# A change to a kernel

A Trainium2 kernel in Tile. Each change is traced through the code before it is run; then its result is given, and at the end why.

## The inputs

From the reference program:

~~~python
kernel_name = 'mk_gps_d1_gnn_r8_d37a01'
~~~

The reference program's inputs, by name, type and shape:

~~~text
x: float32 [6250, 256]
src: int32 [100000]
dst: int32 [100000]
L0_gnn_W_w: float32 [256, 256]
L0_gnn_W_b: float32 [256]
L0_gnn_a_w: float32 [512]
L0_gnn_a_b: float32 [1]
L0_mix_Wq: float32 [256, 256]
L0_mix_Wkv: float32 [512, 256]
L0_mix_Wproj: float32 [256, 256]
L0_mix_bproj: float32 [256]
L0_ffn_router_w: float32 [8, 256]
L0_ffn_w1: float32 [8, 256, 256]
L0_ffn_b1: float32 [8, 256]
L0_ffn_w2: float32 [8, 256, 256]
L0_ffn_b2: float32 [8, 256]
~~~

## The kernel

This version passes the check below. Parts that the changes do not touch are left out, as marked.

~~~python
import struct
from contextlib import ExitStack
import concourse.bass as bass
import concourse.tile as tile
from concourse import mybir
from concourse.masks import make_identity
from concourse._compat import with_exitstack
F32 = mybir.dt.float32
F16 = mybir.dt.float16
BF16 = mybir.dt.bfloat16
I32 = mybir.dt.int32
I16 = mybir.dt.int16
# ... lines 13 to 15 left out
AX = mybir.AxisListType
PSUM = bass.MemoryType.PSUM
DRAM = bass.MemoryType.DRAM
P = 128
N = 6250
D = 256
E = 100000
H = 8
NX = 8
NT = (N + P - 1) // P
NP = NT * P
CH = 17
CAP = CH * P
SLOTS = P * 1024
KB = 0x3C000000
PADSRC = 7000
# ... lines 32 to 42 stand in the diff
    nc = tc.nc
    V, S, G, T, SP = nc.vector, nc.scalar, nc.gpsimd, nc.tensor, nc.sync
    cpool = ctx.enter_context(tc.tile_pool(name="const", bufs=1))
    dpool = ctx.enter_context(tc.tile_pool(name="dram", bufs=1, space=DRAM))
    def const(shape, dt, name):
        return cpool.tile(shape, dt, name=name, tag=name)
# ... lines 49 to 54 stand in the diff
    ident16 = const([P, P], F16, "ident16")
    V.tensor_copy(ident16, ident)
    ones = const([P, P], F32, "ones")
    V.memset(ones, 1.0)
    ones16 = const([P, P], F16, "ones16")
    V.memset(ones16, 1.0)
    mhalf = const([P, GR], F32, "mhalf")
    V.memset(mhalf, -0.5)
    iota_sc = const([P, P, CH], F16, "iota_sc")
    G.iota(iota_sc, pattern=[[1, P], [0, CH]], base=0, channel_multiplier=0,
           allow_small_or_imprecise_dtypes=True)
    nid = const([P, NT], F32, "nid")
    G.iota(nid, pattern=[[P, NT]], base=0, channel_multiplier=1,
           allow_small_or_imprecise_dtypes=True)
    frd = const([P, NT, 2], F32, "frd")
    frm = const([P, NT, 4], BF16, "frm")
    st_i = const([1, NT + 1], I32, "st_i")
    shift = const([P, 1], F32, "shift")
    w1h = const([P, 2, NX, D], F16, "w1h")
    w1l = const([P, 2, NX, D], F16, "w1l")
    w2h = const([P, 2, NX, D], F16, "w2h")
    w2l = const([P, 2, NX, D], F16, "w2l")
    rwh = const([P, 2, NX], F16, "rwh")
    rwl = const([P, 2, NX], F16, "rwl")
    b1t = const([P, 2, NX], F32, "b1t")
    b2s = const([P, GR, D], F16, "b2s")
    c3s = [const([P, GR, 4, NX], F16, f"c3_{i}") for i in range(2)]
    def split(hi, lo, v):
# ... lines 83 to 167 stand in the diff
                SP.dma_start(out=xt[:, :n, :],
                             in_=x[full[0] * P:(full[0] + n) * P, :].rearrange("(n p) d -> p n d", p=P))
# ... lines 170 to 325 stand in the diff
            G.iota(ip, pattern=[[0, 1]], base=0, channel_multiplier=1)
            for c in range(7):
                V.tensor_scalar(sgi[:, c:c + 1], ip, c, 3, op0=ALU.logical_shift_right, op1=ALU.bitwise_and)
            V.tensor_scalar(sgi[:, 7:8], ip, 1, None, op0=ALU.bitwise_and)
            V.tensor_copy(sg[:, 0:8], sgi)
            V.tensor_scalar(sg[:, 0:7], sg[:, 0:7], -1.5, None, op0=ALU.add)
            V.tensor_tensor(sg[:, 0:7], sg[:, 0:7], sg[:, 0:7], op=ALU.mult)
            V.tensor_scalar(sg[:, 0:7], sg[:, 0:7], 1.0, None, op0=ALU.is_gt)
            V.tensor_scalar(sg[:, 0:7], sg[:, 0:7], 2.0, -1.0, op0=ALU.mult, op1=ALU.add)
            V.tensor_scalar(sg[:, 8:9], sg[:, 7:8], -2.0, 1.0, op0=ALU.mult, op1=ALU.add)
# ... lines 336 to 362 stand in the diff
                    neg(cur.rearrange("p (g s) -> p g s", s=4 * b)[:, :, b:3 * b])
                elif k == 10:
                    neg(cur[:, :512], sg[:, 8:9])
                    neg(cur[:, 512:], sg[:, 9:10])
                else:
# ... lines 368 to 387 stand in the diff
            V.tensor_scalar(s32, cur.bitcast(I32), 13, 0x1FFF, op0=ALU.logical_shift_right, op1=ALU.bitwise_and)
# ... lines 389 to 423 stand in the diff
    nid_e = const([P, NX], F32, "nid_e")
    G.iota(nid_e, pattern=[[1, NX]], base=0, channel_multiplier=0, allow_small_or_imprecise_dtypes=True)
    def row(v):
        return v.unsqueeze(1).to_broadcast([P, P, CH])
    A = {}
    M = {}
    def keys(t):
        a = A[t] = {}
        reg = SP.value_load(st_i[0:1, t:t + 1], min_val=0, max_val=E)
        key = mp.tile([P, CH], I32, name="key", bufs=3)
        SP.dma_start(out=key, in_=keys_d[bass.ds(reg, CAP)].rearrange("(p c) -> p c", p=P))
        a["srow"] = mp.tile([P, CAP], I16, name="srow", bufs=3)
        SP.dma_start(out=a["srow"], in_=srcs_d[bass.ds(reg, CAP)].partition_broadcast(P))
        a["key"] = key
    def rest(t):
        a = A[t]
        a["x2"] = mp.tile([P, D], F32, name="x2", bufs=4)
        SP.dma_start(out=a["x2"], in_=x2p_d[t // GR][(t % GR) * P:(t % GR + 1) * P, :])
    def index(t):
        a = A[t]
        a["di"] = mp.tile([P, CH], I32, name="di", bufs=3)
        V.tensor_scalar(a["di"], a["key"], 0x1FFF, None, op0=ALU.bitwise_and)
        si = mp.tile([P, CH], I32, name="si", bufs=2)
        V.tensor_scalar(si, a["key"], 13, 0x1FFF, op0=ALU.logical_shift_right, op1=ALU.bitwise_and)
        a["sl"] = mp.tile([P, CH], F16, name="sl", bufs=4)
        V.tensor_scalar(a["sl"], si, float(-t * P), None, op0=ALU.add)
    def gather(t):
        a = A[t]
        a["g32"] = gp.tile([P, CH, RF], F32, name="gt")
        a["gt"] = a["g32"].bitcast(F16)
        a["fd"] = a["g32"][:, :, P + 1]
        for c in range(CH):
            if c == 5 and ok(t - 3):
                power(t - 3)
            G.indirect_dma_start(out=a["g32"][:, c, :], out_offset=None, in_=table[:, :],
                                 in_offset=bass.IndirectOffsetOnAxis(ap=a["di"][:, c:c + 1], axis=0))
    def power(t):
        a = A[t]
        G.tensor_tensor(a["rs"], a["rs"], mhalf[:, 0:1], op=ALU.pow)
    def one_hot(t):
# ... lines 464 to 467 left out
        a["st"] = mp.tile([P, CAP], BF16, name="st")
        V.tensor_scalar(a["st"], a["srow"], nid[:, t:t + 1], None, op0=ALU.is_equal)
        tick()
    def seg_max(t):
        a = A[t]
        fp = mp.tile([P, CH], F16, name="fp")
        V.tensor_scalar(fp, a["fd"], shift, None, op0=ALU.add)
        tick()
        mm = mp.tile([P, P, CH], F16, name="mm", bufs=1)
        V.tensor_tensor(mm, a["oh"], row(fp), op=ALU.mult)
# ... lines 478 to 514 left out
        V.scalar_tensor_tensor(z, z, 0.2, z, op0=ALU.mult, op1=ALU.max)
# ... lines 516 to 519 left out
    def weight(t):
        a = A[t]
        wh = mp.tile([P, CH], F16, name="wh")
# ... lines 523 to 543 left out
    def head(t):
# ... lines 545 to 550 left out
        a["mv"] = mp.tile([P, 2], F32, name="mv2")
        bst = mp.tile([P, 6], F32, name="bst2")
        x2 = a["x2"]
# ... lines 554 to 565 left out
    def norm(t):
# ... lines 567 to 573 left out
        x2, rs = a["x2"], a["rs"]
        nm = mp.tile([P, 1], F32, name="nm2")
        r1 = mp.tile([P, 1], F32, name="r12")
        V.scalar_tensor_tensor(nm, a["mv"][:, 0:1], -1.0, rs, op0=ALU.mult, op1=ALU.mult)
        yield
        V.tensor_scalar(r1, rs, 1.0, None, op0=ALU.add)
        yield
        tt = mp.tile([P, D], F32, name="tt")
        cat = mp.tile([P, 2, D], F16, name="cat2")
        S.activation(cat[:, 0, :], x2, AF.Identity, scale=rs, bias=nm)
        S.activation(tt, x2, AF.Identity, scale=rs, bias=nm)
# ... lines 585 to 590 left out
        SP.dma_start(out=m["tT"][:, :, i * P:(i + 1) * P], in_=cat.rearrange("p a d -> p (a d)"), transpose=True)
# ... lines 592 to 598 left out
        for kc in range(2):
# ... lines 600 to 623 left out
    def combine(b):
# ... lines 625 to 653 left out
        c3 = m["c3"] = c3s[b % 2]
# ... lines 655 to 666 left out
    def bias2(b):
        m = M[b]
        n = m["n"]
        for i in range(0, n, 2):
            k = min(2, n - i)
            pb = ps1.tile([P, 2, D], F32, name="pb", tag="py", bufs=3)
# ... lines 673 to 676 left out
    def ffn1(u, fs):
        w = u["w"]
        for f in fs:
# ... lines 680 to 695 left out
            u["hs"].append((h32, h16))
    def split_h(u, f):
        w = u["w"]
        h32, h16 = u["hs"][f]
        l16 = mp.tile([P, GR * P], F16, name="l16", bufs=4)
        V.tensor_tensor(l16[:, :w], h32[:, :w], h16[:, :w], op=ALU.subtract)
        tick()
        u["ls"].append(l16)
    def ffn2(u, lo, hi):
        hs, ls = u["hs"], u["ls"]
        for b, e, i, o in u["rows"][lo:hi]:
            m = M[b]
            c = slice(o, o + P)
            py = ps1.tile([P, D], F32, name="py", tag="py", bufs=3)
            k = 0
            for f in range(2):
                for h_, w in ((hs[f][1], w2h), (ls[f], w2h), (hs[f][1], w2l)):
                    T.matmul(py, h_[:, c], w[:, f, e, :], start=(k == 0), stop=(k == 5))
                    k += 1
            acc = m["acc"]
            V.scalar_tensor_tensor(acc[:, i, :], py, m["cw"][:, i, e:e + 1], acc[:, i, :], op0=ALU.mult, op1=ALU.add)
            tick()
            if e == NX - 1:
                t = BATCH[b][i]
                r = rows_of(t)
                SP.dma_start(out=out[t * P:t * P + r, :], in_=acc[:r, i, :])
    def take():
        if not units:
            return None
        u = dict(parts=[], rows=[], w=0, hs=[], ls=[])
        while units and u["w"] + M[units[0][0]]["n"] * P <= GR * P:
            b, e = units.pop(0)
            n = M[b]["n"]
            u["parts"].append((b, e, u["w"]))
            u["rows"] += [(b, e, i, u["w"] + i * P) for i in range(n)]
# ... lines 731 to 735 left out
    for n in sizes:
        t0 = sum(len(q) for q in BATCH)
        BATCH.append(list(range(t0, t0 + n)))
        for i in range(n):
            where[t0 + i] = (len(BATCH) - 1, i)
    assert sum(sizes) == NT
    units = []
    chains = []
    def tick(k=1):
        for _ in range(k):
            for c in list(chains):
                if next(c, "end") == "end":
                    chains.remove(c)
# ... lines 749 to 756 stand in the diff
        keys(2)
        index(0)
        index(1)
        gather(0)
        one_hot(0)
        pend = full = picked = ready = None
        s_ = 0
        while True:
            s_ += 1
            t = s_ - 1
            g = s_ - 2
            h = s_ - 3
            if h > NT and not units and pend is None and full is None and picked is None and ready is None:
                break
            if ok(s_ + 2):
                keys(s_ + 2)
            if ok(t):
                rest(t)
            if ok(s_):
                gather(s_)
            elif ok(h):
                power(h)
            if ready is not None:
                units += [(ready, e) for e in range(NX)]
# ... lines 781 to 783 left out
            up = pend
            if ok(s_ + 1):
                index(s_ + 1)
            if ok(g):
                aggregate(g)
            if picked is not None:
                chains.append(combine(picked))
            if full is not None:
                chains.append(choose(full))
            if ok(t):
                seg_max(t)
            if up:
                split_h(up, 0)
                split_h(up, 1)
            if ok(g):
                hd = head(g)
                next(hd)
                chains.append(hd)
            if ua:
                ffn1(ua, [0])
            if ok(t):
# ... lines 805 to 848 left out
def kernel(**inputs):
# ... lines 850 to 856 left out
    for name in _INS:
        a = _np.ascontiguousarray(inputs[name])
        arrays[f"in_{name}_dram"] = a
        args.append(nc.dram_tensor(f"in_{name}_dram", a.shape, _mybir.dt.from_np(a.dtype), kind="ExternalInput").ap())
    for i, (shape, dtype) in enumerate(_OUTS):
        dt = _mybir.dt.from_np(_np.dtype(dtype))
        args.append(nc.dram_tensor(f"out_{i}_dram", shape, dt, kind="ExternalOutput").ap())
# ... lines 864 to 868 left out
~~~

## The check

Each version is built for the chip and then run in the instruction-level simulator with its race detector on. The run must end, and the outputs must be finite and agree with the reference within bounds. A version can fail by a data race, a semaphore race, a deadlock, NaN or inf, wrong values, a read of memory that it has not written, or a refusal by the build. The simulator fills memory that was never written with NaN and refuses most reads of bytes that still belong to an earlier tile. Tile gives a tile its slot at its first write; tiles of one tag take their slots in the order in which the code first writes them, while other ready work may be reordered; a deadlock over slots is found when the kernel is built.

## Change 1, to the kernel above

~~~diff
--- before.py
+++ after.py
@@ -32,11 +32,14 @@
 RW = 516
 RF = RW // 2
 GR = 4
+SHARE, SWAP = 0.55, 2.5
 TILE_GROUPS = [list(range(g, min(g + GR, NT))) for g in range(0, NT, GR)]
 def bits_to_float(b):
     return struct.unpack("<f", struct.pack("<I", b))[0]
 def rows_of(t):
     return min(P, N - t * P)
+def ok(t):
+    return 0 <= t < NT
 @with_exitstack
 def gps_kernel(ctx: ExitStack, tc: tile.TileContext, x, src, dst, W_w, W_b, a_w, a_b,
                Wq, Wkv, Wproj, bproj, router_w, w1, b1, w2, b2, out):
@@ -49,6 +52,7 @@
     table = dpool.tile([NP, RF], F32, name="table")
     keys_d = dpool.tile([SLOTS], I32, name="keys_d")
     srcs_d = dpool.tile([SLOTS], I16, name="srcs_d")
+    q_d = [dpool.tile([len(g) * P, D], F32, name=f"q_d{i}") for i, g in enumerate(TILE_GROUPS)]
     x2p_d = [dpool.tile([len(g) * P, D], F32, name=f"x2p_d{i}") for i, g in enumerate(TILE_GROUPS)]
     ident = const([P, P], F32, "ident")
     make_identity(nc, ident)
@@ -83,85 +87,22 @@
         S.copy(hi, v)
         V.tensor_tensor(lo, v, hi, op=ALU.subtract)
     with ExitStack() as pro:
+        pro.enter_context(tc.manual_schedule())
         wp = pro.enter_context(tc.tile_pool(name="pro", bufs=1))
         rp = pro.enter_context(tc.tile_pool(name="prot", bufs=2))
-        srt_ps = pro.enter_context(tc.tile_pool(name="srtp", bufs=1, space=PSUM))
         pps = pro.enter_context(tc.tile_pool(name="pps", bufs=1, space=PSUM))
         sI = wp.tile([125, 800], I32, name="sI")
         SP.dma_start(out=sI, in_=src.rearrange("(p c) -> p c", p=125))
         dI = wp.tile([125, 800], I32, name="dI")
         S.dma_start(out=dI, in_=dst.rearrange("(p c) -> p c", p=125))
         K0 = wp.tile([P, 1024], F32, name="K0")
-        G.memset(K0, bits_to_float(KB | (PADSRC << 13)))
+        V.memset(K0, bits_to_float(KB | (PADSRC << 13)))
         V.tensor_scalar(sI, sI, 13, KB, op0=ALU.logical_shift_left, op1=ALU.bitwise_or)
         V.tensor_tensor(K0[:125, :800].bitcast(I32), sI, dI, op=ALU.bitwise_or)
-        def load_T(dst_h, dst_l, w, rows):
-            for r in range(0, rows, P):
-                wt = rp.tile([P, D], F32, name="wt", tag="xn")
-                SP.dma_start(out=wt, in_=w[r:r + P, :])
-                for kc in range(2):
-                    p = pps.tile([P, 512], F32, name="p_wt", tag="xt")
-                    T.transpose(p[:, :P], wt[:, kc * P:(kc + 1) * P], ident)
-                    if dst_l is None:
-                        S.copy(dst_h[:, kc, r:r + P], p[:, :P])
-                    else:
-                        split(dst_h[:, kc, r:r + P], dst_l[:, kc, r:r + P], p[:, :P])
-        NW = D + 2
-        weh = wp.tile([P, 2, NW], F16, name="weh")
-        wel = wp.tile([P, 2, NW], F16, name="wel")
-        we = wp.tile([P, 2, NW], F32, name="we")
-        SP.dma_start(out=we[:, :, :D], in_=W_w.rearrange("(k p) o -> p k o", p=P))
-        acol = wp.tile([P, 4], F32, name="acol")
-        with nc.allow_non_contiguous_dma(reason="a_w by column"):
-            SP.dma_start(out=acol, in_=a_w.rearrange("(j p) -> p j", p=P))
-        wwt = wp.tile([P, 2, D], F32, name="wwt")
-        load_T_tmp = wwt
-        for r in range(2):
-            for kc in range(2):
-                p = pps.tile([P, 512], F32, name="p_wt", tag="xt")
-                T.transpose(p[:, :P], we[:, r, kc * P:(kc + 1) * P], ident)
-                S.copy(load_T_tmp[:, kc, r * P:(r + 1) * P], p[:, :P])
-        for r in range(2):
-            p = pps.tile([P, 512], F32, name="p_wt", tag="xt")
-            for kc in range(2):
-                T.matmul(p[:, :2], wwt[:, kc, r * P:(r + 1) * P], acol[:, kc::2],
-                         start=(kc == 0), stop=(kc == 1))
-            S.copy(we[:, r, D:], p[:, :2])
-        split(weh, wel, we)
-        be = wp.tile([1, NW], F32, name="be")
-        SP.dma_start(out=be[:, :D], in_=W_b[None, :])
-        bcol = wp.tile([P, 2], F32, name="bcol")
-        ab = wp.tile([1, 1], F32, name="ab")
-        with nc.allow_non_contiguous_dma(reason="bias by column"):
-            SP.dma_start(out=bcol, in_=W_b.rearrange("(k p) -> p k", p=P))
-            SP.dma_start(out=ab, in_=a_b[None, :])
-        p = pps.tile([P, 512], F32, name="p_wt", tag="xt")
-        for kc in range(2):
-            T.matmul(p[0:1, :2], bcol[:, kc:kc + 1], acol[:, kc::2], start=(kc == 0), stop=(kc == 1))
-        S.copy(be[:, D:], p[0:1, :2])
-        V.tensor_tensor(be[:, D + 1:], be[:, D + 1:], ab, op=ALU.add)
-        def bias_rows(b, w, name):
-            hl = wp.tile([1, 2, w], F16, name=name + "1")
-            split(hl[:, 0, :], hl[:, 1, :], b)
-            two = wp.tile([2, w], F16, name=name)
-            SP.dma_start(out=two[0:1, :], in_=hl[:, 0, :])
-            SP.dma_start(out=two[1:2, :], in_=hl[:, 1, :])
-            return two
-        be2 = bias_rows(be, NW, "be2")
-        wkvh = wp.tile([P, 2, 2 * D], F16, name="wkvh")
-        wkvl = wp.tile([P, 2, 2 * D], F16, name="wkvl")
-        load_T(wkvh, wkvl, Wkv, 2 * D)
-        wqh = wp.tile([P, 2, D], F16, name="wqh")
-        wql = wp.tile([P, 2, D], F16, name="wql")
-        load_T(wqh, wql, Wq, D)
-        wpt = wp.tile([P, 2, D], F32, name="wpt")
-        load_T(wpt, None, Wproj, D)
-        bp = wp.tile([1, D], F32, name="bp")
-        SP.dma_start(out=bp, in_=bproj[None, :])
-        bp2 = bias_rows(bp, D, "bp2")
-        xT = wp.tile([P, 4, NP], F16, name="xT")
-        def load_x(g):
-            xt = rp.tile([P, GR, D], F32, name="xt", tag="big")
+        xts = {}
+        def load_x(gi):
+            g = TILE_GROUPS[gi]
+            xt = xts[gi] = rp.tile([P, GR, D], F32, name="xt", bufs=3)
             full = [t for t in g if rows_of(t) == P]
             if full:
                 n = len(full)
@@ -170,156 +111,358 @@
             for i, t in enumerate(g):
                 r = rows_of(t)
                 if r < P:
-                    G.memset(xt[:, i, :], 0.0)
+                    V.memset(xt[:, i, :], 0.0)
                     SP.dma_start(out=xt[:r, i, :], in_=x[t * P:t * P + r, :])
-            return xt
+        def scratch(name):
+            return pps.tile([P, 512], F32, name=name, tag="kq", bufs=2)
+        def load_T(parts, w, rows):
+            for r in range(0, rows, P):
+                wt = rp.tile([P, D], F32, name="wt")
+                SP.dma_start(out=wt, in_=w[r:r + P, :])
+                p = scratch("p_wt")
+                for kc in range(2):
+                    T.transpose(p[:, kc * P:(kc + 1) * P], wt[:, kc * P:(kc + 1) * P], ident)
+                pv = p[:, :2 * P].rearrange("p (k r) -> p k r", k=2)
+                d = parts(r)
+                if len(d) == 1:
+                    S.copy(d[0], pv)
+                else:
+                    split(d[0], d[1], pv)
+        NW = D + 2
+        weh = wp.tile([P, 2, NW], F16, name="weh")
+        wel = wp.tile([P, 2, NW], F16, name="wel")
+        kqh = wp.tile([P, 2, 2 * D], F16, name="kqh")
+        kql = wp.tile([P, 2, 2 * D], F16, name="kql")
+        wvh = wp.tile([P, 2, D], F16, name="wvh")
+        wvl = wp.tile([P, 2, D], F16, name="wvl")
+        wpt = wp.tile([P, 2, D], F32, name="wpt")
+        def bias_rows(b, w, name):
+            hl = wp.tile([1, 2, w], F16, name=name + "1")
+            split(hl[:, 0, :], hl[:, 1, :], b)
+            two = wp.tile([2, w], F16, name=name)
+            SP.dma_start(out=two[0:1, :], in_=hl[:, 0, :])
+            SP.dma_start(out=two[1:2, :], in_=hl[:, 1, :])
+            return two
+        load_x(0)
+        we = wp.tile([P, 2, NW], F32, name="we")
+        SP.dma_start(out=we[:, :, :D], in_=W_w.rearrange("(k p) o -> p k o", p=P))
+        acol = wp.tile([P, 4], F32, name="acol")
+        bcol = wp.tile([P, 2], F32, name="bcol")
+        ab = wp.tile([1, 1], F32, name="ab")
+        be = wp.tile([1, NW], F32, name="be")
+        bp = wp.tile([1, D], F32, name="bp")
+        with nc.allow_non_contiguous_dma(reason="vectors by column"):
+            SP.dma_start(out=acol, in_=a_w.rearrange("(j p) -> p j", p=P))
+            SP.dma_start(out=bcol, in_=W_b.rearrange("(k p) -> p k", p=P))
+            SP.dma_start(out=ab, in_=a_b[None, :])
+        SP.dma_start(out=be[:, :D], in_=W_b[None, :])
+        SP.dma_start(out=bp, in_=bproj[None, :])
+        load_x(1)
+        W = {}
+        def weights():
+            wwt = wp.tile([P, 2, D], F32, name="wwt")
+            for r in range(2):
+                p = scratch("p_wt")
+                for kc in range(2):
+                    T.transpose(p[:, kc * P:(kc + 1) * P], we[:, r, kc * P:(kc + 1) * P], ident)
+                S.copy(wwt[:, :, r * P:(r + 1) * P], p[:, :2 * P].rearrange("p (k r) -> p k r", k=2))
+            p = scratch("p_wt")
+            for r in range(2):
+                for kc in range(2):
+                    T.matmul(p[:, 2 * r:2 * r + 2], wwt[:, kc, r * P:(r + 1) * P], acol[:, kc::2],
+                             start=(r == 0 and kc == 0), stop=False)
+            for kc in range(2):
+                T.matmul(p[0:1, 8:10], bcol[:, kc:kc + 1], acol[:, kc::2], start=False, stop=(kc == 1))
+            S.copy(we[:, :, D:], p[:, 0:4].rearrange("p (r c) -> p r c", r=2))
+            S.copy(be[:, D:], p[0:1, 8:10])
+            split(weh, wel, we)
+            yield .6
+            V.tensor_tensor(be[:, D + 1:], be[:, D + 1:], ab, op=ALU.add)
+            W["be2"] = bias_rows(be, NW, "be2")
+            yield .5
+            load_T(lambda r: (kqh[:, :, r:r + P], kql[:, :, r:r + P]), Wkv[0:D, :], D)
+            yield .7
+            load_T(lambda r: (kqh[:, :, D + r:D + r + P], kql[:, :, D + r:D + r + P]), Wq, D)
+            yield .7
+            load_T(lambda r: (wvh[:, :, r:r + P], wvl[:, :, r:r + P]), Wkv[D:2 * D, :], D)
+            yield .7
+            load_T(lambda r: (wpt[:, :, r:r + P],), Wproj, D)
+            W["bp2"] = bias_rows(bp, D, "bp2")
+            yield .3
         def mm3(ps, lh, w_h, w_l, last):
             k = 0
             for kc in range(2):
                 for a, b in ((lh[kc], w_h), (lh[2 + kc], w_h), (lh[kc], w_l)):
                     T.matmul(ps, a, b[:, kc, :], start=(k == 0), stop=(k == 5 and last))
                     k += 1
-        def elu_exp(ps):
-            neg_ = rp.tile([P, D], F32, name="eneg")
-            S.activation(neg_, ps, AF.Relu, scale=-1.0)
-            e_ = rp.tile([P, D], F32, name="eexp")
+        ctx_ps = pps.tile([P, 512], F32, name="ctx_ps")
+        XS, XN, XP = {}, {}, {}
+        RT = {}
+        def stats(t):
+            gi, i = divmod(t, GR)
+            if i == 0:
+                XS[gi] = [rp.tile([P, GR, 2], F32, name="bmv", bufs=3), rp.tile([P, GR], F32, name="rstd", bufs=3),
+                          rp.tile([P, GR], F32, name="nmr", bufs=3)]
+            mv, rstd, nmr = XS[gi]
+            st = rp.tile([P, 6], F32, name="bst")
+            V.bn_stats(st, xts[gi][:, i, :])
+            V.bn_aggr(mv[:, i, :], st)
+            n = len(TILE_GROUPS[gi])
+            if i == n - 1:
+                G.tensor_scalar(rstd[:, :n], mv[:, :n, 1], 1e-5, None, op0=ALU.add)
+                G.tensor_tensor(rstd[:, :n], rstd[:, :n], mhalf[:, :n], op=ALU.pow)
+                G.tensor_tensor(nmr[:, :n], mv[:, :n, 0], rstd[:, :n], op=ALU.mult)
+                G.tensor_scalar(nmr[:, :n], nmr[:, :n], -1.0, None, op0=ALU.mult)
+        def norm_x(t):
+            gi, i = divmod(t, GR)
+            mv, rstd, nmr = XS[gi]
+            xi = xts[gi][:, i, :]
+            xn = rp.tile([P, D], F32, name="xn")
+            cat = rp.tile([P, 2, D], F16, name="cat")
+            S.activation(cat[:, 0, :], xi, AF.Identity, scale=rstd[:, i:i + 1], bias=nmr[:, i:i + 1])
+            S.activation(xn, xi, AF.Identity, scale=rstd[:, i:i + 1], bias=nmr[:, i:i + 1])
+            G.tensor_tensor(cat[:, 1, :], xn, cat[:, 0, :], op=ALU.subtract)
+            xT = XN[t] = rp.tile([P, 4, P], F16, name="xT", bufs=4)
+            SP.dma_start(out=xT, in_=cat.rearrange("p a d -> p (a d)"), transpose=True)
+        def products(t):
+            lh = [XN[t][:, j, :] for j in range(4)]
+            pw = pps.tile([P, 512], F32, name="p_wh", tag="wh", bufs=2)
+            mm3(pw[:, :NW], lh, weh, wel, False)
+            T.matmul(pw[:, :NW], ones16[0:2, :], W["be2"], start=False, stop=True)
+            pk = pps.tile([P, 512], F32, name="p_kq", tag="kq", bufs=2)
+            mm3(pk, lh, kqh, kql, True)
+            pv = pps.tile([P, D], F32, name="p_v", tag="v")
+            mm3(pv, lh, wvh, wvl, True)
+            XP[t] = (pw, pk, pv)
+            del XN[t]
+        def evacuate(t):
+            gi, i = divmod(t, GR)
+            pw, pk, pv = XP.pop(t)
+            if i == 0:
+                RT[gi] = rp.tile([P, GR, RF], F32, name="rt32")
+            rt32 = RT[gi]
+            rt = rt32.bitcast(F16)
+            neg_ = rp.tile([P, 2 * D], F32, name="eneg")
+            S.activation(neg_, pk, AF.Relu, scale=-1.0)
+            v1 = rp.tile([P, D], F32, name="v1", bufs=3)
+            S.copy(v1, pv)
+            e_ = rp.tile([P, 2 * D], F32, name="eexp")
             S.activation(e_, neg_, AF.Exp, scale=-1.0)
-            return e_
-        ctx_ps = pps.tile([P, 512], F32, name="ctx_ps", tag="ctx")
-        def project(g):
-            xt = load_x(g)
+            w32 = rp.tile([P, D], F32, name="w32")
+            S.copy(rt[:, i, :D], pw[:, :D])
+            S.copy(w32, pw[:, :D])
+            S.copy(frd[:, t, :], pw[:, D:NW])
+            G.tensor_tensor(rt[:, i, D + 4:RW], w32, rt[:, i, :D], op=ALU.subtract)
+            kq = rp.tile([P, 2 * D], F32, name="kq1", bufs=3)
+            V.scalar_tensor_tensor(kq, pk, 0.0, e_, op0=ALU.max, op1=ALU.add)
+            SP.dma_start(out=q_d[gi][i * P:(i + 1) * P, :], in_=kq[:, D:])
+            XP[t] = (kq, v1)
+            g = TILE_GROUPS[gi]
             n = len(g)
-            st = rp.tile([P, GR, 6], F32, name="bst")
-            mv = rp.tile([P, GR, 2], F32, name="bmv")
-            rstd = rp.tile([P, GR], F32, name="rstd")
-            nmr = rp.tile([P, GR], F32, name="nmr")
-            for i in range(n):
-                V.bn_stats(st[:, i, :], xt[:, i, :])
-                V.bn_aggr(mv[:, i, :], st[:, i, :])
-            G.tensor_scalar(rstd[:, :n], mv[:, :n, 1], 1e-5, None, op0=ALU.add)
-            G.tensor_tensor(rstd[:, :n], rstd[:, :n], mhalf[:, :n], op=ALU.pow)
-            G.tensor_tensor(nmr[:, :n], mv[:, :n, 0], rstd[:, :n], op=ALU.mult)
-            G.tensor_scalar(nmr[:, :n], nmr[:, :n], -1.0, None, op0=ALU.mult)
-            rt32 = rp.tile([P, GR, RF], F32, name="rt32")
-            rt = rt32.bitcast(F16)
-            G.memset(rt[:, :, D:D + 2], 1.0)
-            for i, t in enumerate(g):
-                c0 = t * P
-                r = rows_of(t)
-                xn = rp.tile([P, D], F32, name="xn", tag="xn")
-                S.activation(xn, xt[:, i, :], AF.Identity, scale=rstd[:, i:i + 1], bias=nmr[:, i:i + 1])
-                cat = rp.tile([P, 2, D], F16, name="cat", tag="cat")
-                S.activation(cat[:, 0, :], xt[:, i, :], AF.Identity, scale=rstd[:, i:i + 1], bias=nmr[:, i:i + 1])
-                G.tensor_tensor(cat[:, 1, :], xn, cat[:, 0, :], op=ALU.subtract)
-                SP.dma_start(out=xT[:, :, c0:c0 + P], in_=cat.rearrange("p a d -> p (a d)"), transpose=True)
-                lh = [xT[:, j, c0:c0 + P] for j in range(4)]
-                pw = pps.tile([P, 512], F32, name="p_wh", tag="wh")
-                mm3(pw[:, :NW], lh, weh, wel, False)
-                T.matmul(pw[:, :NW], ones16[0:2, :], be2, start=False, stop=True)
-                w32 = rp.tile([P, NW], F32, name="w32")
-                S.copy(w32, pw[:, :NW])
-                S.copy(rt[:, i, :D], pw[:, :D])
-                G.tensor_tensor(rt[:, i, D + 4:RW], w32[:, :D], rt[:, i, :D], op=ALU.subtract)
-                G.tensor_copy(frd[:, t, :], w32[:, D:])
-                G.tensor_copy(rt32[:, i, P + 1:P + 2], w32[:, D:D + 1])
-                pk = pps.tile([P, 512], F32, name="p_kv", tag="kv")
-                mm3(pk, lh, wkvh, wkvl, True)
-                ek = elu_exp(pk[:, :D])
-                k1 = rp.tile([P, D], F32, name="k1", tag="k1")
-                V.scalar_tensor_tensor(k1, pk[:, :D], 0.0, ek, op0=ALU.max, op1=ALU.add)
-                v1 = rp.tile([P, D], F32, name="v1", tag="v1")
-                S.copy(v1, pk[:, D:])
-                for hh in range(2):
-                    cs = slice(hh * P, (hh + 1) * P)
-                    T.matmul(ctx_ps[:, cs], v1[:r, cs], k1[:r, cs], start=(t == 0 and hh == 0), stop=False)
-                T.matmul(ctx_ps[:, 2 * P:2 * P + D], ones[:r, :], k1[:r, :], start=False, stop=(t == NT - 1))
-            SP.dma_start(out=table[g[0] * P:(g[0] + n) * P, :].rearrange("(n p) w -> p n w", p=P),
-                         in_=rt32[:, :n, :])
-        for g in TILE_GROUPS:
-            project(g)
-        for dh, dl, w in ((w1h, w1l, w1), (w2h, w2l, w2)):
-            for e in range(0, NX, 2):
-                ws = rp.tile([P, 2, 2, D], F32, name="ws", tag="big")
+            if i == n - 1:
+                V.memset(rt[:, :, D:D + 2], 1.0)
+                V.tensor_copy(rt32[:, :n, P + 1], frd[:, g[0]:g[0] + n, 0])
+                SP.dma_start(out=table[g[0] * P:(g[0] + n) * P, :].rearrange("(n p) w -> p n w", p=P),
+                             in_=rt32[:, :n, :])
+        def context(t):
+            kq, v1 = XP.pop(t)
+            r = rows_of(t)
+            for hh in range(2):
+                cs = slice(hh * P, (hh + 1) * P)
+                T.matmul(ctx_ps[:, cs], v1[:r, cs], kq[:r, cs], start=(t == 0 and hh == 0), stop=False)
+                T.matmul(ctx_ps[:, 2 * P + hh:2 * P + hh + 1], kq[:r, cs], ones[:r, 0:1], start=False,
+                         stop=(t == NT - 1 and hh == 1))
+        def experts():
+            for dh, dl, w in ((w1h, w1l, w1), (w2h, w2l, w2)):
+                for e in range(0, NX, 2):
+                    ws = rp.tile([P, 2, 2, D], F32, name="ws")
+                    for kc in range(2):
+                        SP.dma_start(out=ws[:, kc, :, :],
+                                     in_=w[e:e + 2, kc * P:(kc + 1) * P, :].rearrange("e p f -> p e f"))
+                    yield
+                    S.copy(dh[:, :, e:e + 2, :], ws)
+                    G.tensor_tensor(dl[:, :, e:e + 2, :], ws, dh[:, :, e:e + 2, :], op=ALU.subtract)
+                    yield
+        def small_weights():
+            rws = wp.tile([NX, D], F32, name="rws")
+            SP.dma_start(out=rws, in_=router_w)
+            with nc.allow_non_contiguous_dma(reason="b1 by column"):
                 for kc in range(2):
-                    SP.dma_start(out=ws[:, kc, :, :], in_=w[e:e + 2, kc * P:(kc + 1) * P, :].rearrange("e p f -> p e f"))
-                G.tensor_copy(dh[:, :, e:e + 2, :], ws)
-                G.tensor_tensor(dl[:, :, e:e + 2, :], ws, dh[:, :, e:e + 2, :], op=ALU.subtract)
-        rws = wp.tile([NX, D], F32, name="rws")
-        SP.dma_start(out=rws, in_=router_w)
-        for kc in range(2):
-            p = pps.tile([P, 512], F32, name="p_wt", tag="xt")
-            T.transpose(p[:, :NX], rws[:, kc * P:(kc + 1) * P], ident[:NX, :NX])
-            split(rwh[:, kc, :], rwl[:, kc, :], p[:, :NX])
-        with nc.allow_non_contiguous_dma(reason="b1 by column"):
+                    SP.dma_start(out=b1t[:, kc, :], in_=b1[:, kc * P:(kc + 1) * P].rearrange("e p -> p e"))
+            b2f = wp.tile([3 * NX, D], F32, name="b2f")
+            for j in range(3):
+                SP.dma_start(out=b2f[j * NX:(j + 1) * NX, :], in_=b2)
+            V.memset(b2s, 0.0)
+            for c3 in c3s:
+                V.memset(c3, 0.0)
+            yield 0.
+            p = scratch("p_wt")
             for kc in range(2):
-                SP.dma_start(out=b1t[:, kc, :], in_=b1[:, kc * P:(kc + 1) * P].rearrange("e p -> p e"))
-        b2f = wp.tile([3 * NX, D], F32, name="b2f")
-        for j in range(3):
-            SP.dma_start(out=b2f[j * NX:(j + 1) * NX, :], in_=b2)
-        b2h = wp.tile([3 * NX, D], F16, name="b2h")
-        S.copy(b2h, b2f)
-        b2l = wp.tile([3 * NX, D], F16, name="b2l")
-        V.tensor_tensor(b2l, b2f, b2h, op=ALU.subtract)
-        G.memset(b2s, 0.0)
-        for c3 in c3s:
-            G.memset(c3, 0.0)
-        for i in range(GR):
-            SP.dma_start(out=b2s[32 * i:32 * i + 2 * NX, i, :], in_=b2h[0:2 * NX, :])
-            SP.dma_start(out=b2s[32 * i + 2 * NX:32 * i + 3 * NX, i, :], in_=b2l[2 * NX:, :])
+                T.transpose(p[:, kc * NX:(kc + 1) * NX], rws[:, kc * P:(kc + 1) * P], ident[:NX, :NX])
+            split(rwh, rwl, p[:, :2 * NX].rearrange("p (k e) -> p k e", k=2))
+            b2h = wp.tile([3 * NX, D], F16, name="b2h")
+            S.copy(b2h, b2f)
+            b2l = wp.tile([3 * NX, D], F16, name="b2l")
+            V.tensor_tensor(b2l, b2f, b2h, op=ALU.subtract)
+            for i in range(GR):
+                SP.dma_start(out=b2s[32 * i:32 * i + 2 * NX, i, :], in_=b2h[0:2 * NX, :])
+                SP.dma_start(out=b2s[32 * i + 2 * NX:32 * i + 3 * NX, i, :], in_=b2l[2 * NX:, :])
+            yield .5
         ksum = wp.tile([P, D], F32, name="ksum")
-        S.copy(ksum, ctx_ps[:, 2 * P:])
-        rks = wp.tile([P, D], F32, name="rks")
-        V.tensor_scalar(rks, ksum, 1e-30, None, op0=ALU.max)
-        V.reciprocal(rks, rks)
-        ctxT = wp.tile([P, 2, P], F32, name="ctxT")
-        G.memset(ctxT, 0.0)
-        for hh in range(2):
-            for j in range(4):
-                b = slice(j * 32, (j + 1) * 32)
-                c = slice(hh * P + j * 32, hh * P + (j + 1) * 32)
-                V.tensor_tensor(ctxT[b, hh, b], ctx_ps[b, c], rks[b, c], op=ALU.mult)
         mph = wp.tile([P, 2, D], F16, name="mph")
         mpl = wp.tile([P, 2, D], F16, name="mpl")
-        for hh in range(2):
-            p = pps.tile([P, 512], F32, name="p_wt", tag="xt")
-            T.matmul(p[:, :D], ctxT[:, hh, :], wpt[:, hh, :], start=True, stop=True)
-            split(mph[:, hh, :], mpl[:, hh, :], p[:, :D])
-        def mix(gi, g):
-            n = len(g)
-            xt = load_x(g)
-            x2 = rp.tile([P, GR, D], F32, name="x2s")
-            den = rp.tile([P, GR, H], F32, name="den")
-            qks = []
-            for i, t in enumerate(g):
-                c0 = t * P
-                pq = pps.tile([P, 512], F32, name="p_q", tag="kv")
-                mm3(pq[:, :D], [xT[:, j, c0:c0 + P] for j in range(4)], wqh, wql, True)
-                eq = elu_exp(pq[:, :D])
-                q1 = rp.tile([P, D], F32, name="q1", tag="xn")
-                V.scalar_tensor_tensor(q1, pq[:, :D], 0.0, eq, op0=ALU.max, op1=ALU.add)
-                qk = rp.tile([P, D], F32, name="qk", bufs=GR)
-                G.tensor_tensor(qk, q1, ksum, op=ALU.mult)
-                V.tensor_reduce(den[:, i, :], qk.rearrange("p (h d) -> p h d", h=H), axis=AX.X, op=ALU.add)
-                qks.append(qk)
-            V.tensor_scalar(den[:, :n, :], den[:, :n, :], 1e-6, None, op0=ALU.max)
-            V.reciprocal(den[:, :n, :], den[:, :n, :])
-            for i, t in enumerate(g):
-                q2 = rp.tile([P, D], F32, name="q2", tag="k1")
-                G.tensor_tensor(q2.rearrange("p (h d) -> p h d", h=H), qks[i].rearrange("p (h d) -> p h d", h=H),
-                                den[:, i, :].unsqueeze(2).to_broadcast([P, H, D // H]), op=ALU.mult)
-                cat = rp.tile([P, 2, D], F16, name="cat", tag="cat")
-                S.copy(cat[:, 0, :], q2)
-                G.tensor_tensor(cat[:, 1, :], q2, cat[:, 0, :], op=ALU.subtract)
-                qT = rp.tile([P, 4, P], F16, name="qT")
-                SP.dma_start(out=qT, in_=cat.rearrange("p a d -> p (a d)"), transpose=True)
-                po = pps.tile([P, 512], F32, name="p_o", tag="wh")
-                mm3(po[:, :D], [qT[:, j, :] for j in range(4)], mph, mpl, False)
-                T.matmul(po[:, :D], ones16[0:2, :], bp2, start=False, stop=True)
-                V.tensor_tensor(x2[:, i, :], po[:, :D], xt[:, i, :], op=ALU.add)
-            SP.dma_start(out=x2p_d[gi].rearrange("(n p) d -> p n d", p=P), in_=x2[:, :n, :])
-        for gi, g in enumerate(TILE_GROUPS):
-            mix(gi, g)
-        with tc.high_priority():
+        def fold():
+            kc4 = wp.tile([P, 4], F32, name="kc4")
+            S.copy(kc4[:, 0:2], ctx_ps[:, 2 * P:2 * P + 2])
+            V.tensor_scalar(kc4[:, 2:4], kc4[:, 0:2], 1e-30, None, op0=ALU.max)
+            V.reciprocal(kc4[:, 2:4], kc4[:, 2:4])
+            kb = wp.tile([P, 4, P], F32, name="kb")
+            V.tensor_copy(kb, kc4.unsqueeze(2).to_broadcast([P, 4, P]))
+            p = scratch("p_ks")
+            for j in range(4):
+                T.matmul(p[:, j * P:(j + 1) * P], kb[:, j, :], ident, start=(j == 0), stop=(j == 3))
+            S.copy(ksum, p[:, :D])
+            rks = wp.tile([P, D], F32, name="rks")
+            S.copy(rks, p[:, D:])
+            ctxT = wp.tile([P, 2, P], F32, name="ctxT")
+            V.memset(ctxT, 0.0)
+            for hh in range(2):
+                for j in range(4):
+                    b = slice(j * 32, (j + 1) * 32)
+                    c = slice(hh * P + j * 32, hh * P + (j + 1) * 32)
+                    V.tensor_tensor(ctxT[b, hh, b], ctx_ps[b, c], rks[b, c], op=ALU.mult)
+            p = scratch("p_mp")
+            for hh in range(2):
+                T.matmul(p[:, hh * D:(hh + 1) * D], ctxT[:, hh, :], wpt[:, hh, :], start=(hh == 0), stop=(hh == 1))
+            split(mph, mpl, p.rearrange("p (h d) -> p h d", h=2))
+        QG, QK, QT, PO = {}, {}, {}, {}
+        def load_q(gi):
+            load_x(gi)
+            n = len(TILE_GROUPS[gi])
+            QG[gi] = rp.tile([P, GR, D], F32, name="qg", bufs=3)
+            SP.dma_start(out=QG[gi][:, :n, :], in_=q_d[gi].rearrange("(n p) d -> p n d", p=P))
+        def scale_q(t):
+            gi, i = divmod(t, GR)
+            qk = QG[gi][:, i, :]
+            G.tensor_tensor(qk, qk, ksum, op=ALU.mult)
+        def den_q(t):
+            gi, i = divmod(t, GR)
+            qk = QG[gi][:, i, :]
+            den = rp.tile([P, H], F32, name="den")
+            V.tensor_reduce(den, qk.rearrange("p (h d) -> p h d", h=H), axis=AX.X, op=ALU.add)
+            V.tensor_scalar(den, den, 1e-6, None, op0=ALU.max)
+            V.reciprocal(den, den)
+            q2 = rp.tile([P, D], F32, name="q2")
+            G.tensor_tensor(q2.rearrange("p (h d) -> p h d", h=H), qk.rearrange("p (h d) -> p h d", h=H),
+                            den.unsqueeze(2).to_broadcast([P, H, D // H]), op=ALU.mult)
+            cat = rp.tile([P, 2, D], F16, name="cat")
+            S.copy(cat[:, 0, :], q2)
+            G.tensor_tensor(cat[:, 1, :], q2, cat[:, 0, :], op=ALU.subtract)
+            qT = QT[t] = rp.tile([P, 4, P], F16, name="qT", bufs=4)
+            SP.dma_start(out=qT, in_=cat.rearrange("p a d -> p (a d)"), transpose=True)
+        def out_q(t):
+            qT = QT.pop(t)
+            po = PO[t] = pps.tile([P, 512], F32, name="p_o", tag="wh", bufs=2)
+            mm3(po[:, :D], [qT[:, j, :] for j in range(4)], mph, mpl, False)
+            T.matmul(po[:, :D], ones16[0:2, :], W["bp2"], start=False, stop=True)
+        def add_q(t):
+            gi, i = divmod(t, GR)
+            xt = xts[gi]
+            V.tensor_tensor(xt[:, i, :], PO.pop(t)[:, :D], xt[:, i, :], op=ALU.add)
+            n = len(TILE_GROUPS[gi])
+            if i == n - 1:
+                SP.dma_start(out=x2p_d[gi].rearrange("(n p) d -> p n d", p=P), in_=xt[:, :n, :])
+        cnt = wp.tile([P, NT + 1], F32, name="cnt")
+        negb = wp.tile([P, NT + 1], F32, name="negb")
+        for t in range(NT + 1):
+            G.memset(negb[:, t:t + 1], -bits_to_float(KB | (t * P << 13)) if t == 0 else
+                     -bits_to_float((KB | (t * P << 13)) - 1))
+        V.memset(cnt[:, 0:1], 800.0)
+        def count(t):
+            sgn = rp.tile([P, 800], BF16, name="sgn", bufs=1)
+            S.activation(sgn[:125], K0[:125, :800], AF.Sign, bias=negb[:125, t:t + 1], scale=1.0,
+                         accum_out=cnt[:125, t:t + 1])
+        def starts():
+            cps = scratch("cps")
+            T.matmul(cps[0:1, :NT + 1], ones[:125, 0:1], cnt[:125, :], start=True, stop=True)
+            V.tensor_scalar(st_i, cps[0:1, :NT + 1], -0.5, 0.5 * E, op0=ALU.mult, op1=ALU.add)
+        def pieces():
+            V.tensor_copy(frm[:, :, 0], frd[:, :, 1])
+            fra = wp.tile([P, NT], F32, name="fra")
+            V.tensor_tensor(fra, frd[:, :, 1], frm[:, :, 0], op=ALU.subtract)
+            V.tensor_copy(frm[:, :, 1], fra)
+            V.tensor_tensor(fra, fra, frm[:, :, 1], op=ALU.subtract)
+            V.tensor_copy(frm[:, :, 2], fra)
+            mn = wp.tile([P, 1], F32, name="mn")
+            V.tensor_reduce(mn, frd[:, :, 0], axis=AX.X, op=ALU.min)
+            p = scratch("p_mn")
+            T.transpose(p[0:1, :P], mn, ident)
+            mn1 = wp.tile([1, 1], F32, name="mn1")
+            V.tensor_reduce(mn1, p[0:1, :P], axis=AX.X, op=ALU.min)
+            V.tensor_scalar(mn1, mn1, -1.0, 1.0, op0=ALU.mult, op1=ALU.add)
+            p = scratch("p_sh")
+            T.matmul(p[:, 0:1], ones[0:1, :], mn1, start=True, stop=True)
+            V.tensor_copy(shift, p[:, 0:1])
+        def background():
+            yield from weights()
+            ex = experts()
+            for t in range(8):
+                stats(t)
+                yield .4
+            for t in range(4):
+                norm_x(t)
+                yield .1
+            load_x(2)
+            for r in range(-1, NT + 1):
+                if ok(r):
+                    evacuate(r)
+                    yield .65
+                if ok(r + 1):
+                    products(r + 1)
+                if ok(r + 4) and r + 4 >= 4:
+                    norm_x(r + 4)
+                if ok(r + 8) and r + 8 >= 8:
+                    stats(r + 8)
+                    yield .45
+                if ok(r - 1):
+                    context(r - 1)
+                if (r + 4) % GR == GR - 1 and (r + 4) // GR + 2 < len(TILE_GROUPS) and r + 4 >= 4:
+                    load_x((r + 4) // GR + 2)
+                if r % 3 == 1:
+                    next(ex, None)
+            fold()
+            yield 1.5
+            load_q(0)
+            load_q(1)
+            yield 0.
+            yield from small_weights()
+            pieces()
+            yield .8
+            for t in range(3):
+                scale_q(t)
+            for r in range(-4, NT + 1):
+                if ok(r - 1) and (r - 1) % GR == GR - 1 and (r - 1) // GR + 2 < len(TILE_GROUPS):
+                    pass
+                if ok(r + 6) and r + 6 >= 3:
+                    if (r + 6) % GR == 0 and (r + 6) // GR >= 1 and (r + 6) // GR + 1 < len(TILE_GROUPS):
+                        load_q((r + 6) // GR + 1)
+                    scale_q(r + 6)
+                if ok(r + 4):
+                    den_q(r + 4)
+                    yield .6
+                if ok(r):
+                    out_q(r)
+                if ok(r - 1):
+                    add_q(r - 1)
+                    yield .35
+                c = r + 5
+                if 1 <= c <= NT:
+                    count(c)
+                next(ex, None)
+            for _ in ex:
+                pass
+            starts()
+        def sort():
             sgi = wp.tile([P, 8], I32, name="sgi")
             sg = wp.tile([P, 10], F32, name="sg")
             ip = wp.tile([P, 1], I32, name="ip")
@@ -336,27 +479,25 @@
             V.tensor_scalar(sg[:, 9:10], sg[:, 7:8], 2.0, -1.0, op0=ALU.mult, op1=ALU.add)
             def neg(v, s=-1.0):
                 V.tensor_scalar(v, v, s, None, op0=ALU.mult)
-            def stage(d, s_, w, in_psum):
+            def stage(d, s_, w, hi=None):
                 sv = s_.rearrange("p (g two s) -> p g two s", two=2, s=w)
                 dv = d.rearrange("p (g two s) -> p g two s", two=2, s=w)
-                hi = sv[:, :, 1, :]
-                if in_psum:
-                    up = rp.tile([P, 512], F32, name="srtu")
-                    uv = up.rearrange("p (g s) -> p g s", s=w)
-                    S.copy(uv, hi)
-                    hi = uv
+                hi = sv[:, :, 1, :] if hi is None else hi.rearrange("p (g s) -> p g s", s=w)
                 V.tensor_tensor(dv[:, :, 0, :], sv[:, :, 0, :], hi, op=ALU.min)
                 V.tensor_tensor(dv[:, :, 1, :], sv[:, :, 0, :], hi, op=ALU.max)
-            def swap_layout(s_):
-                ps = srt_ps.tile([P, 1024], F32, name="srtp", tag="srtp")
+            def swap_layout(s_, w):
+                ps = pps.tile([P, 1024], F32, name="srtp")
                 for j in range(8):
                     T.transpose(ps[:, j * P:(j + 1) * P], s_[:, j * P:(j + 1) * P], ident)
-                return ps
+                up = rp.tile([P, 512], F32, name="srtu")
+                S.copy(up.rearrange("p (g s) -> p g s", s=w),
+                       ps.rearrange("p (g two s) -> p g two s", two=2, s=w)[:, :, 1, :])
+                return ps, up
             cur = rp.tile([P, 1024], F32, name="srt")
             V.tensor_copy(cur, K0)
             for k in range(1, 18):
                 b = 1 << (k - 1)
-                ps = False
+                hi = None
                 if k == 1:
                     neg(cur.rearrange("p (g two s) -> p g two s", two=2, s=2)[:, :, 1, :])
                 elif k <= 9:
@@ -368,20 +509,22 @@
                     neg(cur, sg[:, k - 11:k - 10])
                 if k >= 11:
                     w = 1 << (k - 11)
-                    cur = swap_layout(cur)
-                    ps = True
+                    cur, hi = swap_layout(cur, w)
+                    yield "swap"
                     while w >= 1:
                         d = rp.tile([P, 1024], F32, name="srt")
-                        stage(d, cur, w, ps)
-                        cur, ps = d, False
+                        stage(d, cur, w, hi)
+                        yield "stage"
+                        cur, hi = d, None
                         w //= 2
-                    cur = swap_layout(cur)
-                    ps = True
+                    cur, hi = swap_layout(cur, 512)
+                    yield "swap"
                 w = 1 << (min(k, 10) - 1)
                 while w >= 1:
                     d = rp.tile([P, 1024], F32, name="srt")
-                    stage(d, cur, w, ps)
-                    cur, ps = d, False
+                    stage(d, cur, w, hi)
+                    yield "stage"
+                    cur, hi = d, None
                     w //= 2
             SP.dma_start(out=keys_d.rearrange("(p c) -> p c", p=P), in_=cur.bitcast(I32))
             s32 = wp.tile([P, 1024], I32, name="s32")
@@ -389,35 +532,18 @@
             s16 = wp.tile([P, 1024], I16, name="s16")
             V.tensor_copy(s16, s32)
             SP.dma_start(out=srcs_d.rearrange("(p c) -> p c", p=P), in_=s16)
-        cnt = wp.tile([P, NT + 1], F32, name="cnt")
-        negb = wp.tile([P, NT + 1], F32, name="negb")
-        for t in range(NT + 1):
-            G.memset(negb[:, t:t + 1], -bits_to_float(KB | (t * P << 13)) if t == 0 else
-                     -bits_to_float((KB | (t * P << 13)) - 1))
-        for t in range(1, NT + 1):
-            sgn = rp.tile([P, 800], BF16, name="sgn")
-            S.activation(sgn[:125], K0[:125, :800], AF.Sign, bias=negb[:125, t:t + 1], scale=1.0,
-                         accum_out=cnt[:125, t:t + 1])
-        V.memset(cnt[:, 0:1], 800.0)
-        cps = pps.tile([P, 512], F32, name="cps", tag="xt")
-        T.matmul(cps[0:1, :NT + 1], ones[:125, 0:1], cnt[:125, :], start=True, stop=True)
-        V.tensor_scalar(st_i, cps[0:1, :NT + 1], -0.5, 0.5 * E, op0=ALU.mult, op1=ALU.add)
-        V.tensor_copy(frm[:, :, 0], frd[:, :, 1])
-        fra = wp.tile([P, NT], F32, name="fra")
-        V.tensor_tensor(fra, frd[:, :, 1], frm[:, :, 0], op=ALU.subtract)
-        V.tensor_copy(frm[:, :, 1], fra)
-        V.tensor_tensor(fra, fra, frm[:, :, 1], op=ALU.subtract)
-        V.tensor_copy(frm[:, :, 2], fra)
-        mn = wp.tile([P, 1], F32, name="mn")
-        V.tensor_reduce(mn, frd[:, :, 0], axis=AX.X, op=ALU.min)
-        p = pps.tile([P, 512], F32, name="p_wt", tag="xt")
-        T.transpose(p[0:1, :P], mn, ident)
-        mn1 = wp.tile([1, 1], F32, name="mn1")
-        V.tensor_reduce(mn1, p[0:1, :P], axis=AX.X, op=ALU.min)
-        V.tensor_scalar(mn1, mn1, -1.0, 1.0, op0=ALU.mult, op1=ALU.add)
-        p = pps.tile([P, 512], F32, name="p_wt", tag="xt")
-        T.matmul(p[:, 0:1], ones[0:1, :], mn1, start=True, stop=True)
-        V.tensor_copy(shift, p[:, 0:1])
+        bg = background()
+        credit = 0.0
+        for ev in sort():
+            credit += SHARE if ev == "stage" else SWAP
+            while credit > 0:
+                c = next(bg, None)
+                if c is None:
+                    credit = -1e9
+                    break
+                credit -= c
+        for _ in bg:
+            pass
     gp = ctx.enter_context(tc.tile_pool(name="gp", bufs=3))
     mp = ctx.enter_context(tc.tile_pool(name="mp", bufs=2))
     ps1 = ctx.enter_context(tc.tile_pool(name="ps1", bufs=1, space=PSUM))
@@ -749,8 +875,6 @@
     def flush():
         while chains:
             tick()
-    def ok(t):
-        return 0 <= t < NT
     with tc.manual_schedule():
         keys(0)
         keys(1)
~~~

### Trace

1. The hunks, in order.
- Constants `SHARE, SWAP`; `ok` moves to module level.
- New DRAM tiles `q_d`.
- The prologue goes under `tc.manual_schedule()`; pool `srtp` is dropped; the `K0` memset moves to VectorE.
- `load_x` gets tag `xt`, `bufs=3`; `scratch` takes PSUM tag `kq`, `bufs=2`; weight loading becomes the generator `weights`.
- `project` splits into `stats`, `norm_x`, `products`, `evacuate`, `context`, with tags `xT` (4), `wh` (2), `kq` (2), `v`, `kq1` (3), `v1` (3).
- `experts`, `small_weights`, `fold`; `mix` splits into `load_q` (`qg`, 3), `scale_q`, `den_q`, `out_q`, `add_q`.
- `count`, `starts`, `pieces`, `background`.
- The sort becomes a generator; `srtp` comes from `pps`; a driver interleaves both generators.

2. PSUM banks. `kq` 2, `wh` 2, `v` 1, `ctx_ps` 1, `srtp` ([P,1024] f32) 2. The default `bufs=1` gives 8 of 8, which fits exactly.

3. SBUF, in bytes per partition.
- `const`: `ident` 512, `ident16` 256, `ones` 512, `ones16` 256, `mhalf` 16, `iota_sc` 4352, `nid` 196, `frd` 392, `frm` 392, `st_i` 200, `shift` 4, four expert weights 32768, `rwh`/`rwl` 64, `b1t` 64, `b2s` 2048, `c3s` 512, `nid_e` 32. Sum 42576.
- `pro`: `sI`, `dI` 6400; `K0` 4096; `weh`/`wel` 2064; `kqh`/`kql` 4096; `wvh`/`wvl` 2048; `wpt` 2048; bias rows 3084; `we` 2064; columns 28; `be` 1032; `bp` 1024; `wwt` 2048; `rws` 1024; `b2f` 1024; `b2h`/`b2l` 1024; `ksum` 1024; `mph`/`mpl` 2048; `kb` 2048; `rks` 1024; `ctxT` 1024; `s32` 4096; `s16` 2048; the rest about 700. Sum about 47100.
- `prot`: `xt` 12288, `wt` 2048, `xn` 2048, `cat` 2048, `xT` 4096, `rt32` 8256, `eneg` 4096, `v1` 3072, `eexp` 4096, `w32` 2048, `kq1` 6144, `ws` 8192, `qg` 12288, `q2` 2048, `qT` 4096, `sgn` 1600, `srtu` 4096, `srt` 8192, small tiles about 300. Sum about 91000.
- Total about 181 KB against the roughly 208 KiB usable per the Trainium skill's "SBUF — State Buffer". The margin exceeds 25 KiB.

4. Does `xt` (3 slots) block in the first pass? `load_x(0)`, `(1)`, `(2)` fill the slots. The loop condition needs `(r+4)%4==3` and `r+4>=4`: r=3 loads group 3 and needs group 0 free; its last reader `norm_x(3)` ran in the preamble. r=7 loads group 4 after `norm_x(7)` at r=3. r=39 loads group 12, after `norm_x(39)` at r=35 released group 9. `stats(12)` first reads group 3 at r=4, after its load; `stats(48)` at r=40 follows the load at r=39. r=-1 has `r+4=3`, so group 2 is loaded once.

5. Short-lived tags. `xT` 0..3 fill four slots; `products(0)` at r=-1 frees slot 0 before `norm_x(4)` at r=0. In each trip `evacuate(r)` precedes `products(r+1)`, so the single `v` bank is read by `S.copy(v1, pv)` first. `kq1` holds tiles r-1 and r, two of three. `bmv` group 3 begins at r=4, group 0's readers done. `norm_x(48)` at r=44 reads column 0 of `rstd`, written at r=40 since `n=1`.

6. Second pass. `load_q(0)`, `load_q(1)` reuse `xt` after `norm_x(48)`. `load_q((r+6)//4+1)` fires at r=-2 (group 2), r=2 (group 3), r=6 (group 4). Group 2 takes the third slot. Group 3 needs group 0's `xt` free. Its readers are `add_q(0..3)` at r=1..4 and the store after `add_q(3)` at r=4. The load at r=2 is traced before `add_q(1)` (later in r=2), `add_q(2)` and `add_q(3)`.

7. Is that a cycle? `load_x(3)` is `SP.dma_start(out=xt[:, :n, :], ...)`. The release of group 0's `xt` depends on all its accessors, among them `SP.dma_start(out=x2p_d[gi]..., in_=xt[:, :n, :])`, which is traced at r=4 on the same SP queue. With SP held to code order, the load at r=2 waits on the sequencer for a slot that only a later SP instruction frees. A second path exists as well: `add_q(3)` and the store need nothing else from SP after r=2 (`qT` for tile 3 was transposed at r=-1), so the store alone closes the loop. `qg` is harmless: group 0's last reader `den_q(3)` ran at r=-1. The `pass` branch `(r-1)%GR==GR-1` marks the trip r=4, and it issues no load.

8. Can the order be relaxed? If ready work may overtake the blocked load, `den_q(6..8)`, `add_q(1..3)` and the store all depend only on groups 0 to 2, and the slot frees. The line `pro.enter_context(tc.manual_schedule())`, the hand interleave by credits and the hand-pipelined main loop under the same context all point to code order being kept per engine. On that reading the wait never ends, and the pattern repeats at r=6, 10, up to r=38 (group 12).

9. Accumulation flags. In `weights`, one `start=True` clears the bank on all four quadrants; columns 2:4 and 8:10 then overwrite on clear bits and add on their second matmul, the idiom given in the Trainium skill's "PSUM — Partial Sum Buffer". `ctx_ps` columns 0:256, 256 and 257 are disjoint with one start at t=0, hh=0. `p_ks` and `p_mp` write each column range once. The values hold; whether the check accepts the regions of `p` in `weights` whose last matmul has `stop=False`, with the one `stop=True` on `p[0:1, 8:10]`, is not decided by printed lines.

10. `fold`. `kc4[p,hh]` is the k-sum of feature hh·128+p. `kb[:,j,:]` as lhsT against `ident` gives out[m,n]=`kc4[n,j]`, so `ksum` is `p[:, :D]` and `rks` is `p[:, D:]`. The `ctxT` multiply takes one PSUM and one SBUF input on the same partitions.

11. First reads. `rt32` columns: f16 0:256 by `S.copy`, 256:258 by the memset, f32 column 129 (f16 258:260) by `tensor_copy`, 260:516 by GpSimd from SBUF operands; all written before the table store. `count(c)` covers c=1..49 for r=-4..44, column 0 by the memset. `experts` needs 16 steps; r%3==1 over -1..49 gives 1, 4, …, 49, which is 17. `W["be2"]` is set before `products(0)`. `q_d[12]` gets all 128 rows from `kq[:, D:]`.

12. Sort. `swap_layout` reuses the single `srtp` tile only after the `stage` that read the earlier one; `up` is written by ScalarE before VectorE's min and max, which take one PSUM input. The `cat` transposes all issue from SP, one stream.

13. Forecast. Space, operands and first reads close. The open fault is the `xt` slot at r=2 of the second pass: `load_x(3)` on SP waits for a release that needs the later SP store of `x2p_d[0]`. Under code order this is certain on every schedule and would be found when the kernel is built. A pass needs the manual schedule to let the store overtake the load. A deadlock is the expected result.

Verdict before the run: it deadlocks (chance of passing: 24 in 100).

### Result

The version deadlocked.

~~~text
DeadlockException: Deadlock detected!
Tile xt_3521 (needed by I-3522, InstDMACopy from kernel.py::109) is waiting for a slot of tag 'xt' (without tag= or offset=, a tile's tag is its name) of pool 'prot' (bufs=3); all of that tag's slots are held by xt_3335, xt_3339, xt_3429.
Tile cat_3593 (needed by I-3594, InstTensorCopy from kernel.py::359) is waiting for a slot of tag 'cat' (without tag= or offset=, a tile's tag is its name) of pool 'prot' (bufs=2); all of that tag's slots are held by cat_3532, cat_3570.
If the tiles on a line above must be live at the same time, raise bufs= for their tag or give some of them another tag.
  line 988, in kernel: with _tile.TileContext(nc) as tc:
~~~

## Why change 1 failed

Another version passed the same check. Against the failing version:

~~~diff
--- before.py
+++ after.py
@@ -102,7 +102,7 @@
         xts = {}
         def load_x(gi):
             g = TILE_GROUPS[gi]
-            xt = xts[gi] = rp.tile([P, GR, D], F32, name="xt", bufs=3)
+            xt = xts[gi] = rp.tile([P, GR, D], F32, name="xt", bufs=4)
             full = [t for t in g if rows_of(t) == P]
             if full:
                 n = len(full)
@@ -170,11 +170,12 @@
             for r in range(2):
                 for kc in range(2):
                     T.matmul(p[:, 2 * r:2 * r + 2], wwt[:, kc, r * P:(r + 1) * P], acol[:, kc::2],
-                             start=(r == 0 and kc == 0), stop=False)
+                             start=(r == 0 and kc == 0), stop=(r == 1 and kc == 1))
+            pb = scratch("p_wb")
             for kc in range(2):
-                T.matmul(p[0:1, 8:10], bcol[:, kc:kc + 1], acol[:, kc::2], start=False, stop=(kc == 1))
+                T.matmul(pb[0:1, :2], bcol[:, kc:kc + 1], acol[:, kc::2], start=(kc == 0), stop=(kc == 1))
             S.copy(we[:, :, D:], p[:, 0:4].rearrange("p (r c) -> p r c", r=2))
-            S.copy(be[:, D:], p[0:1, 8:10])
+            S.copy(be[:, D:], pb[0:1, :2])
             split(weh, wel, we)
             yield .6
             V.tensor_tensor(be[:, D + 1:], be[:, D + 1:], ab, op=ALU.add)
@@ -426,8 +427,8 @@
                     yield .45
                 if ok(r - 1):
                     context(r - 1)
-                if (r + 4) % GR == GR - 1 and (r + 4) // GR + 2 < len(TILE_GROUPS) and r + 4 >= 4:
-                    load_x((r + 4) // GR + 2)
+                if (r + 4) % GR == GR - 1 and (r + 4) // GR + 3 < len(TILE_GROUPS):
+                    load_x((r + 4) // GR + 3)
                 if r % 3 == 1:
                     next(ex, None)
             fold()
@@ -441,11 +442,9 @@
             for t in range(3):
                 scale_q(t)
             for r in range(-4, NT + 1):
-                if ok(r - 1) and (r - 1) % GR == GR - 1 and (r - 1) // GR + 2 < len(TILE_GROUPS):
-                    pass
                 if ok(r + 6) and r + 6 >= 3:
-                    if (r + 6) % GR == 0 and (r + 6) // GR >= 1 and (r + 6) // GR + 1 < len(TILE_GROUPS):
-                        load_q((r + 6) // GR + 1)
+                    if (r + 8) % GR == 0 and 2 <= (r + 8) // GR < len(TILE_GROUPS):
+                        load_q((r + 8) // GR)
                     scale_q(r + 6)
                 if ok(r + 4):
                     den_q(r + 4)
~~~

The message's first tile line: a new tile of tag `xt` (`bufs=3`), needed by a DMA copy, finds all three slots held. In the second pass `load_q(0)`, `load_q(1)` and the load at r=-2 fill them. `load_q((r + 6) // GR + 1)` at r=2 asks for a fourth, likely `xt_3521`.

Group 0's slot frees only after `add_q(3)` and `SP.dma_start(out=x2p_d[gi]...)`, traced at r=4 on the same SP queue, behind the blocked load. That `tc.manual_schedule()` keeps SP in code order is implied by the message. The `cat` line likely follows: the transposes of `den_q(6)` and `den_q(7)` queue behind the load, so the third `cat` finds two slots held.

The earlier `mix` stored a separate `x2` tile and ran without the manual schedule.

The repair loads group g at r=4g−8 (g=2..12) with `bufs=4`. The slot needed is group g−4's, stored at trip 4(g−4)+4=4g−12, four trips earlier: a cure. With three slots, group g−3's store falls at 4g−8, later in the same trip, so the moved load alone would likely still block (not run). With four slots and the old timing, the load at 4g−10 follows the store at 4g−12 (not run). By this count `bufs=4` is the deciding line.

On a chip. The build stops while the instructions are being ordered, so no program exists and nothing reaches a chip.

The trace in hindsight. Step 7 decided it. Step 7 is false in "A second path exists as well": its own sentence shows that the store alone closes the cycle, so there is one path. Step 8 rested on a guess about `manual_schedule`; the result settles that the store did not overtake the load. Step 9's doubt about regions ending on `stop=False` is not settled by this result, since the build stopped on slots. The trace did not name the `cat` wait.

To carry over. When a prefetching load and the store that frees the same tag's slot share one DMA queue under a manual schedule, compute for each load the trip at which the slot's last accessor is traced, and check that it precedes the load for the given `bufs`.
